# Relative-position attention, a graph of attention nodes, and final normalisation

A Trainium2 kernel in raw Bass, and a series of changes to it. Each change is traced through the code, then its result is given.

The kernel runs a prelude, a first attention over 4 batches in 8 halves of 16 steps, a `graph` phase of 24 attention units of 32 steps, and a closing normalisation. The two attention phases give PE, ACT, DVE, Pool and SP their own instruction streams, and inside a phase only semaphores order one engine against another. In `graph` the PE writes scores to two `psS` tensors, maxima pieces to two `psM` tensors, contexts to `psO`, and everything else to the one shared `psX`. ACT takes exponentials and copies `psO` into the two-slot ring `c32`, DVE reduces maxima and inverts the softmax denominators, and Pool multiplies the contexts by those inverses. Work for later units, such as projections, values and maxima, is placed at fixed steps inside the current unit, and counts such as `pj_copied` and `cn_done` tell the PE when a buffer is ready or free.

## The inputs

The reference program's inputs, by name, type and shape:

~~~text
L0_attn_x: float32 [4, 1024, 128]
L0_attn_mask: bool [4, 256]
L0_attn_W_qk: float32 [128, 1024]
L0_attn_W_v: float32 [128, 128]
L0_attn_W_out: float32 [128, 128]
L0_attn_b_out: float32 [128]
L0_attn_conv: float32 [8, 21]
L0_ffn_ew: float32 [6, 3]
L0_ffn_act_w: float32 [6]
L0_ffn_We: float32 [20, 128, 128]
L0_ffn_be: float32 [20, 128]
L0_ffn_Wq: float32 [6, 128, 128]
L0_ffn_Wk: float32 [6, 128, 128]
L0_ffn_Wv: float32 [6, 128, 128]
L0_ffn_Wo: float32 [6, 128, 128]
L0_ffn_ln_g: float32 [128]
L0_ffn_ln_b: float32 [128]
~~~

## The kernel

This version passes the check below. Parts that the changes do not touch are left out, as marked.

~~~python
from contextlib import ExitStack
import numpy as np
import concourse.bass as bass
from concourse import mybir
F32 = mybir.dt.float32
F32R = mybir.dt.float32r
BF16 = mybir.dt.bfloat16
ACT = mybir.ActivationFunctionType
ALU = mybir.AluOpType
AX = mybir.AxisListType
P = 128
BATCH, TOK, DIM = 4, 1024, 128
HEADS, QUAD, DV = 8, 4, 16
SLOT = 32
CHUNK = 512
NCHUNK = TOK // CHUNK
KB = TOK // P
BPC = CHUNK // P
DQK = 64
MAXPOS = 10
NREL = 2 * MAXPOS + 1
SCALE_A = DQK ** -0.5
KROWS_A = 96
MROW_A = DQK
WIN = 2 * P + MAXPOS
EPS_X = 1e-5
EPS_G = 1e-6
NE = 512
HALF_STEPS = NCHUNK * KB
PIECES = QUAD * KB
NODES = 6
UNITS = NODES * BATCH
SCALE_B = DV ** -0.5
TERMS = ((0, 0), (0, 1), (1, 0), (1, 1), (0, 2), (2, 0))
MROW_B = DV * len(TERMS)
KROWS_B = MROW_B + 3
UNIT_STEPS = 2 * HALF_STEPS
PAIRS = (UNITS - 4) // 2
WP_COLS = 2 * P + 2
WF_COLS = 2 * P + 1
# ... lines 41 to 66 left out
def program(nc, x, w_qk, w_v, w_out, b_out, conv, conv_rev, ew, act_w, We, be, Wq, Wk, Wv, Wo, ln_g, ln_b,
            ident, exchange, out):
    def dram(name, shape):
        return nc.dram_tensor(name, shape, F32, kind="Internal").ap()
# ... lines 71 to 77 left out
    partd = nc.dram_tensor("partd", [P, 2, 3, TOK], BF16, kind="Internal").ap()
    x_rows = x.rearrange("b (t p) d -> b p t d", p=P)
    out_rows = out.rearrange("b (t p) d -> b p t d", p=P)
    with ExitStack() as ctx:
        def psum(name, n):
            return ctx.enter_context(nc.psum_tensor(name, [P, n], F32))
# ... lines 84 to 87 left out
        sid = ctx.enter_context(nc.sbuf_tensor("ident_sb", [P, P], F32))
        stored = ctx.enter_context(nc.semaphore("node_stored"))
        with nc.sbuf_tensor("tab_scores", [P, 2, HEADS, WIN], F32) as tabS, \
                nc.sbuf_tensor("tab_maxima", [P, 2, HEADS, WIN], F32R) as tabM:
# ... lines 92 to 97 left out
def allocators(nc, ctx):
    def sb(name, shape, dt=F32):
        return ctx.enter_context(nc.sbuf_tensor(name, shape, dt))
    def sem(name):
        return ctx.enter_context(nc.semaphore(name))
    return sb, sem
def prelude(nc, psM, psS, psX, sid, exchange, x_rows, conv, conv_rev, ew, act_w, We, be, Wq, Wk, Wv, Wo, ident,
            xnt, ext, wpd, wvd, wfd, tabS, tabM):
    EDGES, EDGE = edges(), We.shape[0]
    with ExitStack() as ctx:
# ... lines 108 to 147 left out
        with nc.Block() as block:
# ... lines 149 to 241 left out
            def _(dve):
# ... lines 243 to 256 left out
                for b in range(BATCH):
# ... lines 258 to 269 left out
                    dve.wait_ge(sd_ready, b + 1)
                    nc.vector.reciprocal(rs[:], sd[:]).then_inc(rs_done, 1)
                    dve.wait_ge(rs_done, b + 1)
                    if b:
# ... lines 274 to 304 left out
                    link(nc.vector.tensor_scalar(bsum[:, 1:2], psX[:, 36:37], aw, None, ALU.mult))
                    nc.vector.tensor_tensor(wfs[:, c, 2 * P:2 * P + 1], bsum[:, 0:1], bsum[:, 1:2],
                                            ALU.add).then_inc(wo_ready, 1)
                for n in range(0, 4 * HEADS, 2):
                    dve.wait_ge(tab_ready, n + 1)
                    nc.vector.tensor_copy(table(n), psS[0][:, 0:WIN]).then_inc(tab_copied[0], 1)
def denominators_turned(nc, dve, c32, den, g, ring, o_copied, den_step, steady):
    copied = known(dve, g + 1)
    dve.wait_ge(steady, 1)
    dve.wait_ge(o_copied, copied)
    nc.vector.transpose(den[:], c32[:, ring]).then_inc(den_step, 1)
def denominators_inverted(nc, dve, den, inv, wide, q, g, cn_done, den_step):
    turned, inverted = known(dve, 3 * g + 1), known(dve, 3 * g + 2)
    if not (isinstance(g, int) and g == 0):
        used = known(dve, g)
        dve.wait_ge(cn_done, used)
    dve.wait_ge(den_step, turned)
    nc.vector.reciprocal(inv[:], den[:].rearrange("p (k r) -> p k r", r=SLOT)[:, :, DV * (1 - q)]).then_inc(den_step, 1)
    dve.wait_ge(den_step, inverted)
    nc.vector.tensor_copy(wide[q][:, :, DV * q:DV * q + DV],
                          inv[:].unsqueeze(2).to_broadcast([P, CHUNK // SLOT, DV])).then_inc(den_step, 1)
def inverses_turned(nc, dve, rec, wide, q, g, rec_ready, den_step, steady):
    spread = known(dve, 3 * g + 3)
    dve.wait_ge(steady, 1)
    dve.wait_ge(den_step, spread)
    nc.vector.transpose(rec[:], wide[q][:].rearrange("p k r -> p (k r)")).then_inc(rec_ready, 1)
def first_attention(nc, psM, psS, psO, psX, sid, x_rows, w_qk, w_v, w_out, b_out, conv, xnt, x1d, node, tabS, tabM,
                    stored):
    with ExitStack() as ctx:
# ... lines 334 to 379 left out
        PJ = 8
        PJ_ORDER = [(qk, j, c) for j in range(2) for qk in range(2) for c in range(NCHUNK)]
        TWICE_STEP = {2: 0, 3: 1, 5: 4, 6: 5}
        Q_PJ = [n for n in range(PJ) if not PJ_ORDER[n][0]]
        V_STEP, MT_STEP, FIRST_M, M_STEPS = 4, 15, 4, 11
        FO = {0: 5, 1: 11}
        FT = {0: 8, 1: 14}
# ... lines 387 to 391 left out
        with nc.Block() as block:
# ... lines 393 to 405 left out
                def maxima(hh, q):
                    sp.wait_ge(mt_copied, hh + 1)
                    for k in range(2):
                        row = qlm[q][MROW_A + k:MROW_A + k + 1, :, :].bitcast(F32)
                        sp.dma_start(row.rearrange("o i (t n) -> o (i t) n", t=KB), mhl[:, k].bitcast(F32)).then_inc(mrow, D16)
# ... lines 411 to 452 left out
                def project(hh, q, n):
                    qk, j, c = PJ_ORDER[n]
                    if q == 0 and n == 0:
                        pe.wait_ge(xn_in, (hh // 2 + 1) * D16)
                    if n >= 4:
                        pe.wait_ge(pj_low, PJ * hh + n - 3)
                    elif n == 0 and not (isinstance(hh, int) and hh == 0):
                        pe.wait_ge(mx_done, PIECES * hh)
                    col = qk * HEADS * DQK + (QUAD * q + 2 * j) * DQK
                    pe.matmul(pj_bank(n), wqk[:, col:col + P], xnb[:, CHUNK * c:CHUNK * c + CHUNK],
                              start=True, stop=True).then_inc(pj_ready, 1)
                def values(hh, q):
                    for kb in range(KB):
                        ins = pe.matmul(psX[:, 64 * kb:64 * kb + 64], xnb[:, P * kb:P * kb + P],
                                        wv[:, 64 * q:64 * q + 64], start=True, stop=True)
                    ins.then_inc(v_ready, 1)
# ... lines 469 to 516 left out
                def output(b, c):
                    pe.wait_ge(cn_done, 2 * NCHUNK * b + NCHUNK + c + 1)
                    for t in range(BPC):
                        ins = pe.matmul(psX[:, P * t:P * t + P], cn[:, 1, c, P * t:P * t + P], wo[:],
                                        start=True, stop=True)
                    ins.then_inc(fo_ready, 1)
# ... lines 523 to 527 left out
                def half(hh, b, q, first, last):
                    for s in range(HALF_STEPS):
                        scores(hh, q, s, 0)
                        scores(hh, q, s, 1)
                        if not last:
                            for p in pieces_at(s)[:2]:
                                maxima(hh + 1, 1 - q, p)
                            if s < PJ // 2:
                                project(hh + 1, 1 - q, 2 * s)
                            if s == V_STEP:
                                pe.wait_ge(mt_copied, hh + 1)
                                values(hh + 1, 1 - q)
                            if s == MT_STEP:
                                if not (first and q == 0):
                                    pe.wait_ge(ft_copied, NCHUNK * b + q)
                                else:
                                    pe.wait_ge(v_copied, hh + 2)
                                turn_maxima(hh + 1)
                        if s == FO[q] and not (first and q == 0):
                            if last:
                                pe.wait_ge(mt_copied, hh + 1)
                            else:
                                pe.wait_ge(v_copied, hh + 2)
                            output(b - 1 + q, 1 - q)
                        if s == FT[q] and not (first and q == 0):
                            pe.wait_ge(fo_copied, NCHUNK * b + q)
                            turn_rows(b - 1 + q, 1 - q)
                        scores(hh, q, s, 2)
                        scores(hh, q, s, 3)
                        if not last and s < PJ // 2:
                            project(hh + 1, 1 - q, 2 * s + 1)
                        if s:
                            contexts(hh, q, s - 1)
                        elif not (first and q == 0):
                            contexts(hh - 1, 1 - q, HALF_STEPS - 1)
                        if not last:
                            for p in pieces_at(s)[2:]:
                                maxima(hh + 1, 1 - q, p)
# ... lines 566 to 588 left out
            def _(act):
                def high(hh, q, n):
                    qk, j, c = PJ_ORDER[n]
                    act.wait_ge(pj_ready, PJ * hh + n + 1)
                    for k in range(2):
                        ins = act.activation((qhh, khl)[qk][q][0:DQK, 2 * j + k, CHUNK * c:CHUNK * c + CHUNK],
                                             pj_bank(n)[DQK * k:DQK * k + DQK, :], ACT.Identity)
                    ins.then_inc(pj_high, 1)
# ... lines 597 to 602 left out
                def values(hh, q):
                    act.wait_ge(v_ready, hh + 1)
                    act.activation(vs[q][:, :, :, DV * q:DV * q + DV], psX[:].rearrange("p (k i d) -> p k i d", k=KB, i=QUAD),
                                   ACT.Identity).then_inc(v_copied, 1)
                def root(b, c):
                    act.wait_ge(ve_ready, NCHUNK * b + c + 1)
                    act.activation(sd[:], mv[:, :, 1], ACT.Sqrt).then_inc(sd_ready, 1)
                def turned(b, c):
                    f = NCHUNK * b + c
                    act.wait_ge(ft_ready, f + 1)
                    if not (isinstance(f, int) and f == 0):
                        act.wait_ge(stored, f * D16)
                    act.activation(nt[:], psX[:], ACT.Identity).then_inc(ft_copied, 1)
                def context_copy(g, ring):
                    act.wait_ge(pv_done, KB * (g + 1))
                    if not (isinstance(g, int) and g < 2):
                        act.wait_ge(cn_done, g - 1)
                    act.activation(c32[:, ring], psO[:], ACT.Identity).then_inc(o_copied, 1)
                def half(hh, b, q, first, last):
                    begin = first and q == 0
                    for s in range(HALF_STEPS):
                        if not (begin and s < 2):
                            act.wait_ge(pv_done, HALF_STEPS * hh + s - 1)
                        at = (0, NREL - 1)[side(s % KB, s // KB)[0]]
                        for i in range(QUAD):
                            n = QUAD * s + i
                            act.wait_ge(s_ready, QUAD * HALF_STEPS * hh + n + 1)
                            act.activation(pt[:, s % 2, i], psS[n % 2][:], ACT.Exp, scale=SCALE_A,
                                           bias=cb[:, QUAD * q + i, at:at + 1]
                                           ).then_inc(exp_done, 1)
                            if i == 1:
                                if not last and s == V_STEP:
                                    values(hh + 1, 1 - q)
                                if s == FO[q] + 1 and not begin:
                                    root(b - 1 + q, 1 - q)
                                if s == FT[q] and not begin:
                                    turned(b - 1 + q, 1 - q)
                            if i == 1 and s % KB == 1 and not (begin and s == 1):
                                context_copy(NCHUNK * hh + s // KB - 1, (s // KB + 1) % 2)
                            if i == 0 and not last and s in TWICE_STEP:
                                twice(hh + 1, 1 - q, TWICE_STEP[s])
                            if i >= 2 and not last and s < PJ // 2:
                                high(hh + 1, 1 - q, 2 * s + i - 2)
                act.wait_ge(cb_in, D16)
                act.wait_ge(consts, 1)
                for n in range(PJ):
                    high(0, 0, n)
# ... lines 650 to 663 left out
            def _(dve):
# ... lines 665 to 674 left out
                def maxima(hh, p):
                    dve.wait_ge(mx_ready, PIECES * hh + p + 1)
                    if p == 0 and not (isinstance(hh, int) and hh == 0):
                        dve.wait_ge(mx_final, hh)
                    nc.vector.tensor_reduce(mx2[:, p], psM[p % 2][:].rearrange("p (c n) -> p c n", c=NCHUNK), AX.X,
                                            ALU.max).then_inc(mx_done, 1)
                def maxima_final(hh, q):
                    dve.wait_ge(mx_done, PIECES * (hh + 1))
                    nc.vector.tensor_tensor(mx3[:], mx2[:], cm[:, QUAD * q:QUAD * q + QUAD].rearrange(
                        "p i t c -> p (i t) c"), ALU.add).then_inc(mx_biased, 1)
# ... lines 685 to 688 left out
                def turned_maxima(hh):
                    dve.wait_ge(mt_ready, hh + 1)
                    if not (isinstance(hh, int) and hh == 0):
                        dve.wait_ge(mrow, 2 * hh * D16)
                    nc.vector.tensor_copy(mhl[:, 0], psX[0:PIECES, 0:P]).then_inc(mt_high, 1)
                    dve.wait_ge(mt_high, hh + 1)
                    nc.vector.tensor_tensor(mhl[:, 1], psX[0:PIECES, 0:P], mhl[:, 0].bitcast(F32),
                                            ALU.subtract).then_inc(mt_copied, 1)
                def rows_out(b, c):
                    f = NCHUNK * b + c
# ... lines 699 to 707 left out
                    ins.then_inc(stats_done, 1)
                    dve.wait_ge(consts, 1)
                    dve.wait_ge(stats_done, f + 1)
                    for t in range(BPC):
# ... lines 712 to 715 left out
                def rows_norm(b, c):
                    f = NCHUNK * b + c
                    dve.wait_ge(sd_ready, f + 1)
                    nc.vector.reciprocal(rs[:], sd[:]).then_inc(rs_done, 1)
                    dve.wait_ge(rs_done, f + 1)
                    dve.wait_ge(x1_out, (f + 1) * D16)
# ... lines 722 to 725 left out
                def half(hh, b, q, first, last):
                    begin = first and q == 0
                    for s in range(HALF_STEPS):
                        if not last:
                            for p in pieces_at(s)[:2]:
                                maxima(hh + 1, p)
                            if s < PJ // 2:
                                low(hh + 1, 1 - q, 2 * s)
                                low(hh + 1, 1 - q, 2 * s + 1)
                            if s == MT_STEP:
                                turned_maxima(hh + 1)
                        gq, g, ring = (q if s > KB else 1 - q), NCHUNK * hh + s // KB - 1, (s // KB + 1) % 2
                        if s % KB == 1 and not (begin and s == 1):
                            denominators_turned(nc, dve, c32, den, g, ring, o_copied, den_step, consts)
                        if s % KB == 2 and not (begin and s == 2):
                            denominators_inverted(nc, dve, den, inv, wide, gq, g, cn_done, den_step)
                        if s % KB == 3 and not (begin and s == 3):
                            inverses_turned(nc, dve, rec, wide, gq, g, rec_ready, den_step, consts)
                        if s == FO[q] and not begin:
                            rows_out(b - 1 + q, 1 - q)
                        if s == FT[q] - 1 and not begin:
                            rows_norm(b - 1 + q, 1 - q)
                        if not last:
                            for p in pieces_at(s)[2:]:
                                maxima(hh + 1, p)
                            if s == MT_STEP - 1:
                                maxima_final(hh + 1, 1 - q)
# ... lines 753 to 757 left out
                for t in range(KB):
                    for c in range(NCHUNK):
                        ins = nc.vector.tensor_scalar(cm[:, :, t, c], cb[:, :, (NREL - 1, 0)[side(t, c)[0]]], 1.0 / SCALE_A, None,
                                                      ALU.mult)
                ins.then_inc(consts, 1)
                for n in range(PJ):
                    low(0, 0, n)
# ... lines 765 to 769 left out
                half(1, 0, 1, True, False)
                with dve.Fori(1, BATCH - 1) as b:
                    half(2 * b, b, 0, False, False)
                    half(2 * b + 1, b, 1, False, False)
                half(2 * BATCH - 2, BATCH - 1, 0, False, False)
                half(2 * BATCH - 1, BATCH - 1, 1, False, True)
                g = 2 * NCHUNK * BATCH - 1
                denominators_turned(nc, dve, c32, den, g, 1, o_copied, den_step, consts)
                denominators_inverted(nc, dve, den, inv, wide, 1, g, cn_done, den_step)
                inverses_turned(nc, dve, rec, wide, 1, g, rec_ready, den_step, consts)
                rows_out(BATCH - 1, 1)
                rows_norm(BATCH - 1, 1)
            @block.gpsimd
            def _(pool):
                def normalise(hh, q, c):
                    g = NCHUNK * hh + c
                    pool.wait_ge(rec_ready, g + 1)
                    if not (isinstance(hh, int) and hh < 2):
                        pool.wait_ge(fo_ready, hh - q - NCHUNK + c + 1)
                    if not q:
                        nc.gpsimd.tensor_tensor(cn[:, 0, c], c32[:, c], rec[:], ALU.mult).then_inc(cn_done, 1)
                        return
                    nc.gpsimd.tensor_tensor(cn[:, 1, c], c32[:, c], rec[:], ALU.mult).then_inc(cn_alone, 1)
                    pool.wait_ge(cn_alone, hh + c)
                    nc.gpsimd.tensor_tensor(cn[:, 1, c], cn[:, 1, c], cn[:, 0, c], ALU.add).then_inc(cn_done, 1)
                def again(hh, q, kb):
                    start = isinstance(hh, int) and hh == 0
                    if start and kb == 0:
                        pool.wait_ge(pj_high, PJ)
                    if not start:
                        used = known(pool, QUAD * (HALF_STEPS * (hh - 1) + KB + kb + 1))
                        pool.wait_ge(consts, 1)
                        pool.wait_ge(s_ready, used)
                    cols = slice(P * kb, P * kb + P)
                    nc.gpsimd.tensor_scalar(khm[0:DQK, :, cols], khl[q][0:DQK, :, cols].bitcast(F32), 0.0, None, ALU.add
                                            ).then_inc(k_again, 1)
                def half(hh, q, first, last):
                    if not (first and q == 0):
                        normalise(hh - 1, 1 - q, 1)
                    if not last:
                        for kb in range(2):
                            again(hh + 1, 1 - q, kb)
                    normalise(hh, q, 0)
                    if not last:
                        for kb in range(2, KB):
                            again(hh + 1, 1 - q, kb)
                for q in range(2):
                    nc.gpsimd.memset(qlm[q][DQK:KROWS_A].bitcast(F32), 0.0)
                nc.gpsimd.memset(khm[DQK:KROWS_A].bitcast(F32), 0.0).then_inc(padded, 1)
                pool.wait_ge(padded, 1)
                nc.gpsimd.memset(khm[MROW_A:MROW_A + 2].bitcast(F32), -1.0).then_inc(padded, 1)
                for kb in range(KB):
                    again(0, 0, kb)
# ... lines 823 to 829 left out
                normalise(2 * BATCH - 1, 1, 1)
def known(eng, value):
    return value if isinstance(value, int) else eng.snap(eng.to_reg(value))
def one(i):
    return slice(i, i + 1) if isinstance(i, int) else bass.ds(i, 1)
def graph(nc, psM, psS, psO, psX, sid, wpd, wvd, wfd, node, partd, stored):
    with ExitStack() as ctx:
# ... lines 837 to 869 left out
        PJ = 2 * NCHUNK
        NS = QUAD * UNIT_STEPS
        NM = 2 * PIECES
        NG = 2 * NCHUNK
        STACK = 2 * len(TERMS) * D16
        PER_STEP = NM // UNIT_STEPS
        PJ_STEP = {10: 0, 12: 1, 14: 2, 16: 3}
        V_STEP = {6: 0, 8: 1}
        MT1_STEP, FIN1_STEP, MT0_STEP, FIN0_STEP = 1, 5, 18, 29
        GROUP_STEP = {KB * g + 1: g for g in range(NG)}
        def is_first(u):
            return isinstance(u, int) and u == 0
        def split(eng, vec, w, n):
            qk, c = n // NCHUNK, n % NCHUNK
            cols = slice(CHUNK * c, CHUNK * c + CHUNK)
            eng.wait_ge(pj_copied, PJ * w + n + 1)
            if not (is_first(w) and n == 0):
                eng.wait_ge(split_done, PJ * w + n)
            vec.tensor_tensor(part[:, qk, 1, cols], full[:, qk, cols], part[:, qk, 0, cols], ALU.subtract)
            vec.tensor_tensor(rest[:], full[:, qk, cols], part[:, qk, 0, cols], ALU.subtract).then_inc(rest_done, 1)
            eng.wait_ge(rest_done, PJ * w + n + 1)
            vec.tensor_tensor(part[:, qk, 2, cols], rest[:], part[:, qk, 1, cols], ALU.subtract).then_inc(split_done, 1)
        with nc.Block() as block:
            @block.sync
            def _(sp):
# ... lines 895 to 898 left out
                def load_projection(w):
# ... lines 900 to 902 left out
                    if not is_first(w):
                        sp.wait_ge(pj_copied, used)
                    sp.wait_ge(stored, there)
                    sp.dma_start(wp[:], row(wpd, c)).then_inc(p_in, D16)
                    sp.dma_start(xq[:], row(node, query_at)).then_inc(p_in, D16)
                    sp.dma_start(xk[:], row(node, key_at)).then_inc(p_in, D16)
                def load_values(w):
                    used, there = at(2 * w), at(NCHUNK * D16 * (w + 1))
                    c, value_at = at(w // BATCH), at((w // BATCH + 1) // 2 * BATCH + w % BATCH)
                    if not is_first(w):
                        sp.wait_ge(v_ready, used)
                    sp.wait_ge(stored, there)
                    sp.dma_start(wv[:], row(wvd, c)).then_inc(v_in, D16)
                    sp.dma_start(xv[:], row(node, value_at)).then_inc(v_in, D16)
# ... lines 917 to 949 left out
                def unit(u, par, look):
                    if look >= 1:
                        stack(u + 1, 1 - par, 1)
                    if look >= 2:
                        load_projection(u + 2)
                    if look >= 1:
                        load_values(u + 1)
                    maxima_rows(u, par, 1)
                    if not is_first(u):
                        store(u - 1, 1)
                    load_residual(u)
                    if look >= 2:
                        spill(u + 2)
                        stack(u + 2, par, 0)
                    if look >= 1:
                        maxima_rows(u + 1, 1 - par, 0)
                    store(u, 0)
# ... lines 967 to 985 left out
            def _(pe):
                def project(w, n):
                    qk, c = n // NCHUNK, n % NCHUNK
                    if n == 0:
                        pe.wait_ge(p_in, 3 * D16 * (w + 1))
                    pe.matmul(psX[:], wp[:, P * qk:P * qk + P], (xq, xk)[qk][:, CHUNK * c:CHUNK * c + CHUNK],
                              start=True, stop=True).then_inc(pj_ready, 1)
                def values(w, n):
                    if n == 0:
                        pe.wait_ge(v_in, 2 * D16 * (w + 1))
                    for t in range(BPC):
                        kb = BPC * n + t
                        ins = pe.matmul(psX[:, P * t:P * t + P], xv[:, P * kb:P * kb + P], wv[:],
                                        start=True, stop=True)
                    ins.then_inc(v_ready, 1)
# ... lines 1001 to 1011 left out
                def turn_maxima(w, q):
                    pe.wait_ge(mx_done, NM * w + PIECES * (q + 1))
                    pe.transpose(psX[0:PIECES, 0:P], mx[:, PIECES * q:PIECES * q + PIECES], sid[:]).then_inc(mt_ready, 1)
                def scores(u, par, s, i):
                    n = QUAD * s + i
# ... lines 1017 to 1024 left out
                def contexts(u, par, s):
# ... lines 1026 to 1029 left out
                    if kb == 0 and not (is_first(u) and g == 0):
                        pe.wait_ge(o_copied, NG * u + g)
                    for i in range(QUAD):
                        ins = pe.matmul(psO[SLOT * i:SLOT * i + SLOT, :], vs[par][:, kb, QUAD * (s // HALF_STEPS) + i],
                                        pt[:, s % 2, i], start=kb == 0, stop=kb == KB - 1)
                    ins.then_inc(pv_done, 1)
                def output(u, c):
                    pe.wait_ge(f_in, 2 * D16 * (u + 1))
                    pe.wait_ge(cn_done, NG * u + NCHUNK + c + 1)
                    pe.matmul(psX[:], wf[:, 0:P], xf[:, CHUNK * c:CHUNK * c + CHUNK], start=True, stop=False)
                    pe.matmul(psX[:], wf[:, P:2 * P], cn[:, 1, c], start=False, stop=True).then_inc(fin_ready, 1)
                def unit(u, par, look):
                    for s in range(UNIT_STEPS):
                        scores(u, par, s, 0)
                        scores(u, par, s, 1)
                        if look >= 1:
                            for p in range(PER_STEP * s, PER_STEP * (s + 1)):
                                maxima(u + 1, 1 - par, p)
                        if s == MT1_STEP:
                            if is_first(u):
                                pe.wait_ge(mt_copied, 1)
                            else:
                                pe.wait_ge(fin_copied, NCHUNK * u - 1)
                            turn_maxima(u, 1)
                        if s == FIN1_STEP and not is_first(u):
                            pe.wait_ge(mt_copied, 2 * (u + 1))
                            output(u - 1, 1)
                        if s in V_STEP and look >= 1:
                            if V_STEP[s]:
                                pe.wait_ge(v_copied, 2 * (u + 1) + 1)
                            elif is_first(u):
                                pe.wait_ge(mt_copied, 2)
                            else:
                                pe.wait_ge(fin_copied, NCHUNK * u)
                            values(u + 1, V_STEP[s])
                        if s in PJ_STEP and look >= 2:
                            if PJ_STEP[s]:
                                pe.wait_ge(pj_copied, PJ * (u + 2) + PJ_STEP[s])
                            else:
                                pe.wait_ge(v_copied, 2 * (u + 2))
                            project(u + 2, PJ_STEP[s])
                        if s == MT0_STEP and look >= 1:
                            if look >= 2:
                                pe.wait_ge(pj_copied, PJ * (u + 3))
                            else:
                                pe.wait_ge(v_copied, 2 * (u + 2))
                            turn_maxima(u + 1, 0)
                        if s == FIN0_STEP:
                            if look >= 1:
                                pe.wait_ge(mt_copied, 2 * (u + 1) + 1)
                            else:
                                pe.wait_ge(fin_copied, NCHUNK * u)
                            output(u, 0)
                        scores(u, par, s, 2)
                        scores(u, par, s, 3)
                        if s:
                            contexts(u, par, s - 1)
                        elif not is_first(u):
                            contexts(u - 1, 1 - par, UNIT_STEPS - 1)
# ... lines 1089 to 1118 left out
                contexts(UNITS - 1, 1, UNIT_STEPS - 1)
                pe.wait_ge(fin_copied, NCHUNK * UNITS - 1)
                output(UNITS - 1, 1)
            @block.scalar
            def _(act):
                def project(w, n):
                    qk, c = n // NCHUNK, n % NCHUNK
                    cols = slice(CHUNK * c, CHUNK * c + CHUNK)
                    act.wait_ge(pj_ready, PJ * w + n + 1)
                    if n == 0 and not is_first(w):
                        act.wait_ge(stacked[1], STACK * w)
                    act.activation(full[:, qk, cols], psX[:], ACT.Identity, bias=wp[:, 2 * P + qk:2 * P + qk + 1])
                def high(n):
                    qk, c = n // NCHUNK, n % NCHUNK
                    cols = slice(CHUNK * c, CHUNK * c + CHUNK)
                    act.activation(part[:, qk, 0, cols], psX[:], ACT.Identity,
                                   bias=wp[:, 2 * P + qk:2 * P + qk + 1]).then_inc(pj_copied, 1)
                def values(w, par, n):
                    act.wait_ge(v_ready, 2 * w + n + 1)
                    for q in range(2):
                        heads = slice(QUAD * q, QUAD * q + QUAD)
                        ins = act.activation(vs[par][:, BPC * n:BPC * n + BPC, heads, DV * q:DV * q + DV],
                                             psX[:].rearrange("p (k h d) -> p k h d", k=BPC, h=HEADS)[:, :, heads],
                                             ACT.Identity)
                    ins.then_inc(v_copied, 1)
                def turned_maxima(w, q):
                    act.wait_ge(mt_ready, 2 * w + q + 1)
                    if q:
                        act.wait_ge(mrow[0], 3 * D16 * (w + 1))
                    elif not is_first(w):
                        act.wait_ge(mrow[1], 3 * D16 * w)
                    act.activation(m32[:], psX[0:PIECES, 0:P], ACT.Identity)
                    act.activation(mpart[:, 0], psX[0:PIECES, 0:P], ACT.Identity).then_inc(mt_copied, 1)
                def output(u, c):
                    act.wait_ge(fin_ready, NCHUNK * u + c + 1)
                    if not is_first(u):
                        act.wait_ge(stored, D16 * (NCHUNK * (u - 1 + BATCH) + c + 1))
                    act.activation(nt[:, c], psX[:], ACT.Identity, bias=wf[:, 2 * P:2 * P + 1]).then_inc(fin_copied, 1)
                def context_copy(u, g):
                    act.wait_ge(pv_done, UNIT_STEPS * u + KB * (g + 1))
                    if not (is_first(u) and g < 2):
                        act.wait_ge(cn_done, NG * u + g - 1)
                    act.activation(c32[:, g % 2], psO[:], ACT.Identity).then_inc(o_copied, 1)
                def unit(u, par, look):
                    for s in range(UNIT_STEPS):
                        if not (is_first(u) and s < 2):
                            act.wait_ge(pv_done, UNIT_STEPS * u + s - 1)
                        for i in range(QUAD):
                            n = QUAD * s + i
                            act.wait_ge(s_ready, NS * u + n + 1)
                            act.activation(pt[:, s % 2, i], psS[n % 2][:], ACT.Exp, scale=SCALE_B
                                           ).then_inc(exp_done, 1)
                            if i == 1 and s in GROUP_STEP and not (is_first(u) and s == 1):
                                if s == 1:
                                    context_copy(u - 1, NG - 1)
                                else:
                                    context_copy(u, GROUP_STEP[s] - 1)
                            if i == QUAD - 1:
                                if s == MT1_STEP:
                                    turned_maxima(u, 1)
                                if s == MT0_STEP and look >= 1:
                                    turned_maxima(u + 1, 0)
                                if s == FIN1_STEP and not is_first(u):
                                    output(u - 1, 1)
                                if s in V_STEP and look >= 1:
                                    values(u + 1, 1 - par, V_STEP[s])
                                if s in PJ_STEP and look >= 2:
                                    project(u + 2, PJ_STEP[s])
                                if s == FIN0_STEP:
                                    output(u, 0)
                            if i == 1 and s - 1 in PJ_STEP and look >= 2:
                                high(PJ_STEP[s - 1])
                for n in range(PJ):
                    project(0, n)
                    high(n)
                act.wait_ge(ones, 1)
                for n in range(2):
                    values(0, 0, n)
                for n in range(PJ):
                    project(1, n)
                    high(n)
                turned_maxima(0, 0)
                unit(0, 0, 2)
                with act.Fori(0, PAIRS) as i:
                    unit(2 * i + 1, 1, 2)
                    unit(2 * i + 2, 0, 2)
                unit(UNITS - 3, 1, 2)
# ... lines 1206 to 1210 left out
            def _(dve):
                def maxima(w, p):
                    dve.wait_ge(mx_ready, NM * w + p + 1)
                    if p % PIECES == 0 and not is_first(w):
                        dve.wait_ge(mt_ready, 2 * w - 1 + p // PIECES)
                    nc.vector.tensor_reduce(mx[:, p:p + 1], psM[p % 2][:], AX.X, ALU.max).then_inc(mx_done, 1)
                def unit(u, par, look):
                    for s in range(UNIT_STEPS):
                        if look >= 1:
                            for p in range(PER_STEP * s, PER_STEP * (s + 1)):
                                maxima(u + 1, p)
                        n = s // KB - 1
                        g = NG * u + n
                        if s % KB == 1 and not (is_first(u) and s == 1):
                            denominators_turned(nc, dve, c32, den, g, n % 2, o_copied, den_step, ones)
                        if s % KB == 2 and not (is_first(u) and s == 2):
                            denominators_inverted(nc, dve, den, inv, wide, n // 2 % 2, g, cn_done, den_step)
                        if s % KB == 3 and not (is_first(u) and s == 3):
                            inverses_turned(nc, dve, rec, wide, n // 2 % 2, g, rec_ready, den_step, ones)
                for i in range(2):
                    nc.vector.memset(wide[i][:], 0.0)
                    for q in range(2):
                        ins = nc.vector.memset(vs[i][:, :, QUAD * q:QUAD * q + QUAD, DV * (1 - q):DV * (2 - q)], 1.0)
                ins.then_inc(ones, 1)
                for n in range(PJ):
                    split(dve, nc.vector, 0, n)
                for i in range(2):
                    ins = nc.vector.memset(ks[i][MROW_B:P], -1.0)
                ins.then_inc(minus, 1)
                for p in range(NM):
                    maxima(0, p)
                unit(0, 0, 2)
                with dve.Fori(0, PAIRS) as i:
                    unit(2 * i + 1, 1, 2)
                    unit(2 * i + 2, 0, 2)
                unit(UNITS - 3, 1, 2)
                unit(UNITS - 2, 0, 1)
                unit(UNITS - 1, 1, 0)
                g = NG * UNITS - 1
                denominators_turned(nc, dve, c32, den, g, 1, o_copied, den_step, ones)
                denominators_inverted(nc, dve, den, inv, wide, 1, g, cn_done, den_step)
                inverses_turned(nc, dve, rec, wide, 1, g, rec_ready, den_step, ones)
            @block.gpsimd
            def _(pool):
                def split_maxima(w, q):
                    pool.wait_ge(mt_copied, 2 * w + q + 1)
                    nc.gpsimd.tensor_tensor(mpart[:, 1], m32[:], mpart[:, 0], ALU.subtract)
                    nc.gpsimd.tensor_tensor(mrest[:], m32[:], mpart[:, 0], ALU.subtract).then_inc(mp_step, 1)
                    pool.wait_ge(mp_step, 2 * w + q + 1)
                    nc.gpsimd.tensor_tensor(mpart[:, 2], mrest[:], mpart[:, 1], ALU.subtract).then_inc(mp_done, 1)
                def normalise(u, g):
                    pool.wait_ge(rec_ready, NG * u + g + 1)
                    if not is_first(u):
                        pool.wait_ge(fin_ready, NCHUNK * (u - 1) + g % 2 + 1)
                    c = g % 2
                    if g < 2:
                        nc.gpsimd.tensor_tensor(cn[:, 0, c], c32[:, c], rec[:], ALU.mult).then_inc(cn_done, 1)
                        return
                    nc.gpsimd.tensor_tensor(cn[:, 1, c], c32[:, c], rec[:], ALU.mult).then_inc(cn_alone, 1)
                    pool.wait_ge(cn_alone, NCHUNK * u + c + 1)
                    nc.gpsimd.tensor_tensor(cn[:, 1, c], cn[:, 1, c], cn[:, 0, c], ALU.add).then_inc(cn_done, 1)
                def unit(u, look):
                    if not is_first(u):
                        normalise(u - 1, NG - 1)
                    split_maxima(u, 1)
                    if look >= 2:
                        split(pool, nc.gpsimd, u + 2, 0)
                    normalise(u, 0)
                    if look >= 2:
                        for n in range(1, PJ):
                            split(pool, nc.gpsimd, u + 2, n)
                    normalise(u, 1)
                    if look >= 1:
                        split_maxima(u + 1, 0)
                    normalise(u, 2)
                for n in range(PJ):
                    split(pool, nc.gpsimd, 1, n)
                split_maxima(0, 0)
                unit(0, 2)
                with pool.Fori(0, PAIRS) as i:
                    unit(2 * i + 1, 2)
                    unit(2 * i + 2, 2)
                unit(UNITS - 3, 2)
                unit(UNITS - 2, 1)
                unit(UNITS - 1, 0)
                normalise(UNITS - 1, NG - 1)
def finish(nc, psM, sid, node, x1d, ln_g, ln_b, out_rows):
    with ExitStack() as ctx:
# ... lines 1299 to 1313 left out
        LINKS = 3
        with nc.Block() as block:
            @block.sync
            def _(sp):
                for k, w in enumerate((ln_g, ln_b)):
                    sp.dma_start(gb[:, k], w.rearrange("(o n) -> o n", o=1).to_broadcast([P, DIM])).then_inc(gb_in, D16)
                for b in range(BATCH):
                    if b >= 2:
                        sp.wait_ge(turned, b - 1)
                    sp.dma_start(nin[:, b % 2], node[UNITS + b]).then_inc(n_in[b % 2], D16)
                    for c in range(NCHUNK):
                        sp.dma_start(x1[:, b, BPC * c:BPC * c + BPC], x1d[NCHUNK * b + c]).then_inc(x_in[b], D16)
# ... lines 1326 to 1384 left out
_IN = ("L0_attn_x", "L0_attn_W_qk", "L0_attn_W_v", "L0_attn_W_out", "L0_attn_b_out", "L0_attn_conv", "conv_reversed",
       "L0_ffn_ew", "L0_ffn_act_w", "L0_ffn_We", "L0_ffn_be", "L0_ffn_Wq", "L0_ffn_Wk", "L0_ffn_Wv", "L0_ffn_Wo",
       "L0_ffn_ln_g", "L0_ffn_ln_b", "identity", "exchange")
def kernel(**inputs):
# ... lines 1389 to 1396 left out
    for name in _IN:
        arrays[f"in_{name}"] = given[name]
        args.append(nc.dram_tensor(f"in_{name}", given[name].shape, F32, kind="ExternalInput").ap())
    out = nc.dram_tensor("out_0", (BATCH, TOK, DIM), F32, kind="ExternalOutput").ap()
# ... lines 1401 to 1403 left out
~~~

## The check

Each version is built for the chip and then run in the instruction-level simulator with its race detector on. The run must end, and the outputs must be finite and agree with the reference within bounds. A version can fail by a data race (a PSUM bank conflict among them), a semaphore race, a deadlock, NaN or inf, wrong values, a read of memory that it has not written, or a refusal by the build. The simulator fills memory that was never written with NaN and refuses most reads of bytes that still belong to an earlier tile.

## Change 1, to the kernel above

~~~diff
--- before.py
+++ after.py
@@ -308,23 +308,21 @@
                 for n in range(0, 4 * HEADS, 2):
                     dve.wait_ge(tab_ready, n + 1)
                     nc.vector.tensor_copy(table(n), psS[0][:, 0:WIN]).then_inc(tab_copied[0], 1)
-def denominators_turned(nc, dve, c32, den, g, ring, o_copied, den_step, steady):
-    copied = known(dve, g + 1)
+def context_done(nc, dve, c32, den, inv, q, g, ring, o_copied, den_step, steady):
+    copied, base = known(dve, g + 1), known(dve, 3 * g)
     dve.wait_ge(steady, 1)
     dve.wait_ge(o_copied, copied)
-    nc.vector.transpose(den[:], c32[:, ring]).then_inc(den_step, 1)
-def denominators_inverted(nc, dve, den, inv, wide, q, g, cn_done, den_step):
-    turned, inverted = known(dve, 3 * g + 1), known(dve, 3 * g + 2)
+    link = chain(dve, den_step, base)
+    link(nc.vector.transpose(den[:], c32[:, ring]))
+    nc.vector.reciprocal(inv[:], den[:].rearrange("p (k r) -> p k r", r=SLOT)[:, :, DV * (1 - q)]).then_inc(den_step, 1)
+def context_inverse(nc, dve, rec, inv, wide, q, g, cn_done, rec_ready, den_step, steady):
+    there, spread = known(dve, 3 * g + 2), known(dve, 3 * g + 3)
     if not (isinstance(g, int) and g == 0):
         used = known(dve, g)
         dve.wait_ge(cn_done, used)
-    dve.wait_ge(den_step, turned)
-    nc.vector.reciprocal(inv[:], den[:].rearrange("p (k r) -> p k r", r=SLOT)[:, :, DV * (1 - q)]).then_inc(den_step, 1)
-    dve.wait_ge(den_step, inverted)
+    dve.wait_ge(den_step, there)
     nc.vector.tensor_copy(wide[q][:, :, DV * q:DV * q + DV],
                           inv[:].unsqueeze(2).to_broadcast([P, CHUNK // SLOT, DV])).then_inc(den_step, 1)
-def inverses_turned(nc, dve, rec, wide, q, g, rec_ready, den_step, steady):
-    spread = known(dve, 3 * g + 3)
     dve.wait_ge(steady, 1)
     dve.wait_ge(den_step, spread)
     nc.vector.transpose(rec[:], wide[q][:].rearrange("p k r -> p (k r)")).then_inc(rec_ready, 1)
@@ -734,13 +732,12 @@
                                 low(hh + 1, 1 - q, 2 * s + 1)
                             if s == MT_STEP:
                                 turned_maxima(hh + 1)
-                        gq, g, ring = (q if s > KB else 1 - q), NCHUNK * hh + s // KB - 1, (s // KB + 1) % 2
                         if s % KB == 1 and not (begin and s == 1):
-                            denominators_turned(nc, dve, c32, den, g, ring, o_copied, den_step, consts)
+                            context_done(nc, dve, c32, den, inv, q if s > KB else 1 - q, NCHUNK * hh + s // KB - 1, (s // KB + 1) % 2,
+                                         o_copied, den_step, consts)
                         if s % KB == 2 and not (begin and s == 2):
-                            denominators_inverted(nc, dve, den, inv, wide, gq, g, cn_done, den_step)
-                        if s % KB == 3 and not (begin and s == 3):
-                            inverses_turned(nc, dve, rec, wide, gq, g, rec_ready, den_step, consts)
+                            context_inverse(nc, dve, rec, inv, wide, q if s > KB else 1 - q, NCHUNK * hh + s // KB - 1, cn_done,
+                                            rec_ready, den_step, consts)
                         if s == FO[q] and not begin:
                             rows_out(b - 1 + q, 1 - q)
                         if s == FT[q] - 1 and not begin:
@@ -773,10 +770,8 @@
                     half(2 * b + 1, b, 1, False, False)
                 half(2 * BATCH - 2, BATCH - 1, 0, False, False)
                 half(2 * BATCH - 1, BATCH - 1, 1, False, True)
-                g = 2 * NCHUNK * BATCH - 1
-                denominators_turned(nc, dve, c32, den, g, 1, o_copied, den_step, consts)
-                denominators_inverted(nc, dve, den, inv, wide, 1, g, cn_done, den_step)
-                inverses_turned(nc, dve, rec, wide, 1, g, rec_ready, den_step, consts)
+                context_done(nc, dve, c32, den, inv, 1, 2 * NCHUNK * BATCH - 1, 1, o_copied, den_step, consts)
+                context_inverse(nc, dve, rec, inv, wide, 1, 2 * NCHUNK * BATCH - 1, cn_done, rec_ready, den_step, consts)
                 rows_out(BATCH - 1, 1)
                 rows_norm(BATCH - 1, 1)
             @block.gpsimd
@@ -873,9 +868,9 @@
         NG = 2 * NCHUNK
         STACK = 2 * len(TERMS) * D16
         PER_STEP = NM // UNIT_STEPS
-        PJ_STEP = {10: 0, 12: 1, 14: 2, 16: 3}
-        V_STEP = {6: 0, 8: 1}
-        MT1_STEP, FIN1_STEP, MT0_STEP, FIN0_STEP = 1, 5, 18, 29
+        PJ_STEP = {9: 0, 11: 1, 13: 2, 15: 3}
+        V_STEP = {5: 0, 7: 1}
+        MT1_STEP, FIN1_STEP, MT0_STEP, FIN0_STEP = 1, 4, 17, 28
         GROUP_STEP = {KB * g + 1: g for g in range(NG)}
         def is_first(u):
             return isinstance(u, int) and u == 0
@@ -1219,14 +1214,12 @@
                         if look >= 1:
                             for p in range(PER_STEP * s, PER_STEP * (s + 1)):
                                 maxima(u + 1, p)
-                        n = s // KB - 1
-                        g = NG * u + n
-                        if s % KB == 1 and not (is_first(u) and s == 1):
-                            denominators_turned(nc, dve, c32, den, g, n % 2, o_copied, den_step, ones)
-                        if s % KB == 2 and not (is_first(u) and s == 2):
-                            denominators_inverted(nc, dve, den, inv, wide, n // 2 % 2, g, cn_done, den_step)
-                        if s % KB == 3 and not (is_first(u) and s == 3):
-                            inverses_turned(nc, dve, rec, wide, n // 2 % 2, g, rec_ready, den_step, ones)
+                        if s in GROUP_STEP and not (is_first(u) and s == 1):
+                            g = GROUP_STEP[s] - 1
+                            context_done(nc, dve, c32, den, inv, g // 2 % 2, NG * u + g, g % 2, o_copied, den_step, ones)
+                        if s - 1 in GROUP_STEP and not (is_first(u) and s == 2):
+                            g = GROUP_STEP[s - 1] - 1
+                            context_inverse(nc, dve, rec, inv, wide, g // 2 % 2, NG * u + g, cn_done, rec_ready, den_step, ones)
                 for i in range(2):
                     nc.vector.memset(wide[i][:], 0.0)
                     for q in range(2):
@@ -1246,10 +1239,8 @@
                 unit(UNITS - 3, 1, 2)
                 unit(UNITS - 2, 0, 1)
                 unit(UNITS - 1, 1, 0)
-                g = NG * UNITS - 1
-                denominators_turned(nc, dve, c32, den, g, 1, o_copied, den_step, ones)
-                denominators_inverted(nc, dve, den, inv, wide, 1, g, cn_done, den_step)
-                inverses_turned(nc, dve, rec, wide, 1, g, rec_ready, den_step, ones)
+                context_done(nc, dve, c32, den, inv, 1, NG * UNITS - 1, 1, o_copied, den_step, ones)
+                context_inverse(nc, dve, rec, inv, wide, 1, NG * UNITS - 1, cn_done, rec_ready, den_step, ones)
             @block.gpsimd
             def _(pool):
                 def split_maxima(w, q):
~~~

The change merges the three DVE functions that invert the softmax denominators into `context_done` and `context_inverse`, run one step apart, and moves most `psX` steps in `graph` one step earlier. Two things are to be checked: whether `den_step` rises by three per group and orders each use of `den`, `inv` and `wide`, and whether each PE write of `psX` follows the last ACT read of its former contents.

`context_done` wraps the transpose into `den` in a `link` from `chain(dve, den_step, base)`, with `base` 3g. In `prelude` a `link` is all that stands between the write of `bsum[:, 1:2]` and the add that reads it. The Trainium skill's VectorE page asks for a semaphore there, so a `link` counts its instruction and holds the next one. The transpose is 3g+1, the reciprocal 3g+2, the copy into `wide` 3g+3. `context_inverse` waits for the last two, so `den` and `inv` are read before group g+1 rewrites them. `cn_done` at g shows that `wide` and `rec` of group g-1 are used up.

In full units `psX` is written at steps 1, 4, 5, 7, 9, 11, 13, 15, 17 and 28. The waits are `fin_copied` 2u-1, `mt_copied` 2u+2, `fin_copied` 2u, `v_copied` 2u+3 and 2u+4, `pj_copied` 4(u+2)+1 to 4(u+3), and `mt_copied` 2u+3. Each names the last ACT read, made at an earlier step; `high(3)` falls at 16. `output(u - 1, 1)` also needs `cn_done` 4u, whose inverses leave DVE at step 2.

Verdict: it passes the check.

Result: the version passed the check.

## Change 2, on top of change 1

~~~diff
--- before.py
+++ after.py
@@ -635,8 +635,6 @@
                                     root(b - 1 + q, 1 - q)
                                 if s == FT[q] and not begin:
                                     turned(b - 1 + q, 1 - q)
-                            if i == 1 and s % KB == 1 and not (begin and s == 1):
-                                context_copy(NCHUNK * hh + s // KB - 1, (s // KB + 1) % 2)
                             if i == 0 and not last and s in TWICE_STEP:
                                 twice(hh + 1, 1 - q, TWICE_STEP[s])
                             if i >= 2 and not last and s < PJ // 2:
~~~

The change removes the two lines in the scalar engine's `half` of `first_attention` that call `context_copy` at steps with `s % KB == 1`. Two things are to be checked: whether `o_copied` still reaches every count that `context_done` and the PE wait for in `first_attention`, and whether `c32` holds each group's contexts from `psO` before `context_done` and `normalise` read it.

`context_copy` ends in `.then_inc(o_copied, 1)`, and `half` called it at steps 1 and 9. With the two lines gone, half 0 adds nothing to `o_copied`. DVE calls `context_done` at step 9 of half 0 with g = 0 and parks on `o_copied` at 1. By the rule that `contexts` shows in `graph`, the PE waits for the same count before group 1 may restart `psO`. ACT at step 10 needs `pv_done` at 9, which is the first contexts step of group 1. So ACT waits for the PE, and the PE waits for a copy that ACT's half no longer makes.

ACT cannot reach the end of its halves by another way. DVE's `turned_maxima(1)` stands at step 15, behind the parked wait, so `mt_copied` stays at 1, and the PE cannot pass `pe.wait_ge(mt_copied, hh + 1)` at step 4 of half 1.

`c32` is left unwritten, but no read of it starts. The transpose sits behind the `o_copied` wait, and Pool's `normalise(0, 0, 0)` needs `rec_ready` at 1, which follows from that transpose. The engines stop for good.

Verdict: it deadlocks.

Result: the version deadlocked.

~~~text
DeadlockException: Deadlock detected!
simulate(): machine quiescent with 28 timeline(s) still parked — deadlock:
  core 0 I-1243: parked on DeviceAcquire { device: Engine { engine: PE, component: WAIT_STAGE }, role: OTHER, parts: DeviceParts { mask: 65535, mode: 0 } }
  core 0 I-1243: parked on SemWait { wait: SyncWait { sync_type: semaphore, id: 161, ant_name: Some("a_o_copied"), wait_mode: sem_ge_imm, wait_value: Some(1), wait_reg: None }, receive_overhead_ns: 29 }
  core 0 I-1244: parked on DeviceAcquire { device: Engine { engine: PE, component: WAIT_STAGE }, role: OTHER, parts: DeviceParts { mask: 65535, mode: 0 } }
  core 0 I-1245: parked on DeviceAcquire { device: Engine { engine: PE, component: WAIT_STAGE }, role: OTHER, parts: DeviceParts { mask: 65535, mode: 0 } }
[cut]
~~~

## Change 3, on top of change 1

~~~diff
--- before.py
+++ after.py
@@ -619,6 +619,8 @@
                 def half(hh, b, q, first, last):
                     begin = first and q == 0
                     for s in range(HALF_STEPS):
+                        if s % KB == 1 and not (begin and s == 1):
+                            context_copy(NCHUNK * hh + s // KB - 1, (s // KB + 1) % 2)
                         if not (begin and s < 2):
                             act.wait_ge(pv_done, HALF_STEPS * hh + s - 1)
                         at = (0, NREL - 1)[side(s % KB, s // KB)[0]]
@@ -635,8 +637,6 @@
                                     root(b - 1 + q, 1 - q)
                                 if s == FT[q] and not begin:
                                     turned(b - 1 + q, 1 - q)
-                            if i == 1 and s % KB == 1 and not (begin and s == 1):
-                                context_copy(NCHUNK * hh + s // KB - 1, (s // KB + 1) % 2)
                             if i == 0 and not last and s in TWICE_STEP:
                                 twice(hh + 1, 1 - q, TWICE_STEP[s])
                             if i >= 2 and not last and s < PJ // 2:
@@ -868,8 +868,8 @@
         NG = 2 * NCHUNK
         STACK = 2 * len(TERMS) * D16
         PER_STEP = NM // UNIT_STEPS
-        PJ_STEP = {9: 0, 11: 1, 13: 2, 15: 3}
-        V_STEP = {5: 0, 7: 1}
+        PJ_STEP = {9: 0, 10: 1, 12: 2, 13: 3}
+        V_STEP = {6: 0, 7: 1}
         MT1_STEP, FIN1_STEP, MT0_STEP, FIN0_STEP = 1, 4, 17, 28
         GROUP_STEP = {KB * g + 1: g for g in range(NG)}
         def is_first(u):
@@ -1123,9 +1123,6 @@
                     if n == 0 and not is_first(w):
                         act.wait_ge(stacked[1], STACK * w)
                     act.activation(full[:, qk, cols], psX[:], ACT.Identity, bias=wp[:, 2 * P + qk:2 * P + qk + 1])
-                def high(n):
-                    qk, c = n // NCHUNK, n % NCHUNK
-                    cols = slice(CHUNK * c, CHUNK * c + CHUNK)
                     act.activation(part[:, qk, 0, cols], psX[:], ACT.Identity,
                                    bias=wp[:, 2 * P + qk:2 * P + qk + 1]).then_inc(pj_copied, 1)
                 def values(w, par, n):
@@ -1156,6 +1153,11 @@
                     act.activation(c32[:, g % 2], psO[:], ACT.Identity).then_inc(o_copied, 1)
                 def unit(u, par, look):
                     for s in range(UNIT_STEPS):
+                        if s in GROUP_STEP and not (is_first(u) and s == 1):
+                            if s == 1:
+                                context_copy(u - 1, NG - 1)
+                            else:
+                                context_copy(u, GROUP_STEP[s] - 1)
                         if not (is_first(u) and s < 2):
                             act.wait_ge(pv_done, UNIT_STEPS * u + s - 1)
                         for i in range(QUAD):
@@ -1163,11 +1165,6 @@
                             act.wait_ge(s_ready, NS * u + n + 1)
                             act.activation(pt[:, s % 2, i], psS[n % 2][:], ACT.Exp, scale=SCALE_B
                                            ).then_inc(exp_done, 1)
-                            if i == 1 and s in GROUP_STEP and not (is_first(u) and s == 1):
-                                if s == 1:
-                                    context_copy(u - 1, NG - 1)
-                                else:
-                                    context_copy(u, GROUP_STEP[s] - 1)
                             if i == QUAD - 1:
                                 if s == MT1_STEP:
                                     turned_maxima(u, 1)
@@ -1181,17 +1178,13 @@
                                     project(u + 2, PJ_STEP[s])
                                 if s == FIN0_STEP:
                                     output(u, 0)
-                            if i == 1 and s - 1 in PJ_STEP and look >= 2:
-                                high(PJ_STEP[s - 1])
                 for n in range(PJ):
                     project(0, n)
-                    high(n)
                 act.wait_ge(ones, 1)
                 for n in range(2):
                     values(0, 0, n)
                 for n in range(PJ):
                     project(1, n)
-                    high(n)
                 turned_maxima(0, 0)
                 unit(0, 0, 2)
                 with act.Fori(0, PAIRS) as i:
~~~

The change moves `context_copy` to the head of its step in both attention phases, folds `high` into ACT's `project` in `graph`, and retimes `PJ_STEP` and `V_STEP`. Two things are to be checked: whether the `pv_done` and `cn_done` counts that `context_copy` awaits can arrive before ACT issues that step's exponentials, and whether both `psX` reads in `project` finish before the PE's next write of `psX`.

`context_copy` now heads its step and waits for `pv_done` at `KB * (g + 1)`: 16hh at step 1, 16hh+8 at step 9. In `graph` it is 32u+s-1. The exponentials' own wait, `HALF_STEPS * hh + s - 1` or `UNIT_STEPS * u + s - 1`, is the same number and already stood ahead of them; PE step s-1 supplies it. `cn_done` asks for the group two back, which used the same `c32` slot. ACT copied it 16 steps earlier and DVE inverted it a step after that. Pool work queued ahead of it also needs older steps: before `normalise(u, 1)`, `split` needs `pj_copied` 4(u+3) from step 13, while the slot is wanted at step 1 of unit u+1.

`project` issues both `psX` reads together and counts `pj_copied` on the second; ACT's queue is strict FIFO. The PE's next projection waits for 4(u+2)+n, and `turn_maxima(u + 1, 0)` for 4(u+3). ACT reads after the fourth exponential of steps 9, 10, 12 and 13, whose scores the PE issues before its next step. Steps 7 and 9 wait for `v_copied` from 6 and 7.

Verdict: it passes the check.

Result: the version passed the check.

## Change 4, to the kernel above

~~~diff
--- before.py
+++ after.py
@@ -1186,17 +1186,13 @@
                                     project(u + 2, PJ_STEP[s])
                                 if s == FIN0_STEP:
                                     output(u, 0)
-                            if i == 1 and s - 1 in PJ_STEP and look >= 2:
-                                high(PJ_STEP[s - 1])
                 for n in range(PJ):
                     project(0, n)
-                    high(n)
                 act.wait_ge(ones, 1)
                 for n in range(2):
                     values(0, 0, n)
                 for n in range(PJ):
                     project(1, n)
-                    high(n)
                 turned_maxima(0, 0)
                 unit(0, 0, 2)
                 with act.Fori(0, PAIRS) as i:
~~~

The change removes every call of `high` from the scalar engine's program in `graph`, in the prologue and in `unit`, and leaves its definition and `project` as they are. Two things are to be checked: whether `pj_copied` still reaches the counts that the PE, SP and `split` wait for, and whether `part[:, qk, 0]` is written for each unit before `split` reads it.

`high` holds the activation that ends in `.then_inc(pj_copied, 1)`. The kernel called it four times for each of units 0 and 1 in the prologue and four times per unit for unit u+2. The waits are numbered by those calls: `split` asks for `PJ * w + n + 1`. With every call gone the count stays at 0. `split(dve, nc.vector, 0, 0)` needs 1, and Pool's first `split` needs 5. The PE's second projection of unit 0 overwrites `psX[:]`. By the rule that `unit` shows, `pj_copied` at the number of projections before it, it parks on `pj_copied` at 1. `pj_ready` then stays at 1 while ACT's `project(0, 1)` wants 2: ACT waits for the PE, and the PE for a count that ACT no longer gives. DVE is parked ahead of `maxima(0, p)`, so `mx_done` stays at 0 and `turn_maxima(0, 0)` could not get its 32 either.

`part[:, qk, 0, cols]` was written in `high`, so `split` would subtract memory that `graph` has not written. This second fault is not met, because `eng.wait_ge(pj_copied, PJ * w + n + 1)` stands ahead of the subtraction.

Verdict: it deadlocks.

Result: the version deadlocked.

~~~text
DeadlockException: Deadlock detected!
simulate(): machine quiescent with 23 timeline(s) still parked — deadlock:
  The program has branches, so an instruction said to be still to come may never run.
  Core 0: PE is stuck at I-8120 (Matmult, kernel.py:991): b_pj_copied (Sem183) is 0 and must be >= 1. Nothing found on this core adds to it.
  Core 0: PL is stuck at I-17154 (EventSemaphore,
~~~

## Change 5, to the kernel above

~~~diff
--- before.py
+++ after.py
@@ -1237,7 +1237,7 @@
                 for i in range(2):
                     ins = nc.vector.memset(ks[i][MROW_B:P], -1.0)
                 ins.then_inc(minus, 1)
-                for p in range(NM):
+                for p in range(PIECES):
                     maxima(0, p)
                 unit(0, 0, 2)
                 with dve.Fori(0, PAIRS) as i:
@@ -1270,8 +1270,7 @@
                     pool.wait_ge(cn_alone, NCHUNK * u + c + 1)
                     nc.gpsimd.tensor_tensor(cn[:, 1, c], cn[:, 1, c], cn[:, 0, c], ALU.add).then_inc(cn_done, 1)
                 def unit(u, look):
-                    if not is_first(u):
-                        normalise(u - 1, NG - 1)
+                    normalise(u - 1, NG - 1)
                     split_maxima(u, 1)
                     if look >= 2:
                         split(pool, nc.gpsimd, u + 2, 0)
@@ -1286,7 +1285,15 @@
                 for n in range(PJ):
                     split(pool, nc.gpsimd, 1, n)
                 split_maxima(0, 0)
-                unit(0, 2)
+                split(pool, nc.gpsimd, 2, 0)
+                normalise(0, 0)
+                split(pool, nc.gpsimd, 2, 1)
+                split_maxima(0, 1)
+                split(pool, nc.gpsimd, 2, 2)
+                split(pool, nc.gpsimd, 2, 3)
+                normalise(0, 1)
+                split_maxima(1, 0)
+                normalise(0, 2)
                 with pool.Fori(0, PAIRS) as i:
                     unit(2 * i + 1, 2)
                     unit(2 * i + 2, 2)
~~~

The change shortens DVE's opening loop over `maxima(0, p)` from `NM` to `PIECES` and writes out Pool's unit 0 with `split_maxima(0, 1)` placed later. Two things are to be checked: whether `mx` and `mx_done` receive every unit-0 reduction that the PE and `turn_maxima(0, 1)` count on, and whether `split_maxima(0, 1)` raises `mp_done` without waiting for work that itself needs those maxima.

`maxima(0, p)` on DVE now runs for 32 pieces instead of `NM` = 64, so `mx_done` stops at 32. DVE goes on to `unit(0, 0, 2)`, where `maxima(1, 0)` waits for `mx_ready` at 64+1 = 65. The pieces share two buffers, `psM[p % 2]`. The PE can fill pieces 32 and 33, whose slots were read by reductions 30 and 31; piece 34 reuses the slot of piece 32 and needs `mx_done` at 33. The PE parks with 34 pieces given out. DVE wants the 65th piece before it reduces another, and the PE wants the 33rd reduction before it gives the 35th. The count of 64 for `turn_maxima(0, 1)` is out of reach as well.

`split_maxima(0, 1)` now stands behind `split(pool, nc.gpsimd, 2, 0)`, which waits for `pj_copied` at 4·2+1 = 9. That count follows the PE's projection at step 10 of unit 0. `unit(0, ...)` on the PE calls pieces of unit 1 only, so the parked piece lies ahead of step 0, and ACT has no score for its first exponential. Pool parks too, and `mp_done` stays at 1.

Verdict: it deadlocks.

Result: the version deadlocked.

~~~text
DeadlockException: Deadlock detected!
simulate(): machine quiescent with 48 timeline(s) still parked — deadlock:
  core 0 I-12943: parked on SemWait { wait: SyncWait { sync_type: semaphore, id: 199, ant_name: Some("b_s_ready"), wait_mode: sem_ge_imm, wait_value: Some(1), wait_reg: None }, receive_overhead_ns: 8 }
  core 0 I-12945: parked on DeviceAcquire { device: Engine { engine: Activation, component: WAIT_STAGE }, role: OTHER, parts: DeviceParts { mask: 65535, mode: 0 } }
  core 0 I-12947: parked on DeviceAcquire { device: Engine { engine: Activation, component: WAIT_STAGE }, role: OTHER, parts: DeviceParts { mask: 65535, mode: 0 } }
  core 0 I-12949: parked on DeviceAcquire { device: Engine { engine: Activation, component: WAIT_STAGE }, role: OTHER, parts: DeviceParts { mask: 65535, mode: 0 } }
[cut]
~~~
